# A hand-synchronised kernel for cross-attention plus a quantised feed-forward layer: batch-pipelined attention with the next batch's preparation interleaved, then a two-deep tile pipeline

A Trainium2 kernel in raw Bass, reviewed for correctness before it was run.

## The reference

~~~python
import numpy as np
import jax
import jax.numpy as jnp
def _softmax(x, axis=-1):
    return jax.nn.softmax(x, axis=axis)
def _gelu(x):
    return jax.nn.gelu(x, approximate=True)
def _silu(x):
    return jax.nn.silu(x)
def _sigmoid(x):
    return jax.nn.sigmoid(x)
def _layernorm(x, axis=-1, eps=1e-05):
    m = jnp.mean(x, axis=axis, keepdims=True)
    v = jnp.var(x, axis=axis, keepdims=True)
    return (x - m) / jnp.sqrt(v + eps)
def _scatter_add(tgt, idx, src, axis=0):
    return tgt.at[idx].add(src)
def _segment_sum(src, seg, n):
    return jax.ops.segment_sum(src, seg, n)
kernel_name = 'mk_xattn_ffn_d1_seqx_r4_c9059f'
def setup_inputs(seed: int=0):
    np.random.seed(seed)
    _w = jnp.asarray
    def _rec_inputs():
        import jax
        import jax.numpy as jnp
        _rk = jax.random.key(seed)
        x = 7.22e-05 + 1 * jax.random.normal(jax.random.fold_in(_rk, 1), (8, 256, 512), jnp.float32)
        _lenS = 256 - jax.random.randint(jax.random.fold_in(_rk, 7), (8,), 0, max(1, 256 // 4) + 1, jnp.int32)
        _lenS2 = 256 - jax.random.randint(jax.random.fold_in(_rk, 8), (8,), 0, max(1, 256 // 4) + 1, jnp.int32)
        _ctx_2048P = jax.random.normal(jax.random.fold_in(_rk, 11), (8, 16, 512), jnp.float32)
        _ctx_2048c = jax.random.dirichlet(jax.random.fold_in(_rk, 511), 0.3 * jnp.ones((16,), jnp.float32), (8, 256))
        _ctx_2048t = jnp.einsum('bsk,bkd->bsd', _ctx_2048c, _ctx_2048P)
        _ctx_2048t = _ctx_2048t * jax.lax.rsqrt(jnp.mean(jnp.square(_ctx_2048t)) + 1e-12) * 0.953939
        ctx_2048 = 4.13588e-05 + 0.999923 * (_ctx_2048t + 0.3 * jax.random.normal(jax.random.fold_in(_rk, 611), (8, 256, 512), jnp.float32))
        return (x, ctx_2048)
    x, ctx_2048 = _rec_inputs()
    def _L0_xattn_setup():
        import jax, jax.numpy as jnp
        import numpy as np
        N_HEAD = 8
        ALPHA = 5.0
        EPS = 1e-12
        def _l2norm(x, axis):
            n = jnp.sqrt(jnp.sum(x * x, axis=axis, keepdims=True))
            return x / jnp.maximum(n, EPS)
        key = jax.random.key(seed)
        kq, kk, kv = jax.random.split(key, 3)
        B, D, T = (4, 256, 512)
        q = jax.random.normal(kq, (B, D, T), dtype=jnp.float32)
        k = jax.random.normal(kk, (B, D, T), dtype=jnp.float32)
        v = jax.random.normal(kv, (B, D, T), dtype=jnp.float32)
        return {'q': q, 'k': k, 'v': v}
    _L0_xattn_all = _L0_xattn_setup()
    _L0_xattn_in = {k: v for k, v in _L0_xattn_all.items() if k in ()}
    del _L0_xattn_all
    def _L0_ffn_setup():
        import jax, jax.numpy as jnp
        import numpy as np
        EPS = 1e-05
        def activation_quant(x):
            scale = 127.0 / jnp.clip(jnp.max(jnp.abs(x), axis=-1, keepdims=True), EPS, None)
            return jnp.clip(jnp.round(x * scale), -128.0, 127.0) / scale
        def weight_quant(w):
            scale = 1.0 / jnp.clip(jnp.mean(jnp.abs(w)), EPS, None)
            return jnp.clip(jnp.round(w * scale), -1.0, 1.0) / scale
        def bitlinear(x, w):
            xq = x + jax.lax.stop_gradient(activation_quant(x) - x)
            wq = w + jax.lax.stop_gradient(weight_quant(w) - w)
            return jnp.einsum('bsd,hd->bsh', xq, wq)
        key = jax.random.key(seed)
        k1, k2, k3 = jax.random.split(key, 3)
        B, S, D, H = (4, 512, 512, 2048)
        x = jax.random.normal(k1, (B, S, D), dtype=jnp.float32)
        w1 = jax.random.normal(k2, (H, D), dtype=jnp.float32) * 0.02
        w2 = jax.random.normal(k3, (D, H), dtype=jnp.float32) * 0.02
        return {'x': x, 'w1': w1, 'w2': w2}
    _L0_ffn_all = _L0_ffn_setup()
    _L0_ffn_in = {k: v for k, v in _L0_ffn_all.items() if k in ('w1', 'w2')}
    del _L0_ffn_all
    return {'x': x, 'ctx_2048': ctx_2048, 'L0_ffn_w1': _L0_ffn_in['w1'], 'L0_ffn_w2': _L0_ffn_in['w2']}
def reference(x, ctx_2048, L0_ffn_w1, L0_ffn_w2):
    import jax
    import jax.numpy as jnp
    def _L0_xattn_ref(q, k, v):
        import jax, jax.numpy as jnp
        import numpy as np
        N_HEAD = 8
        ALPHA = 5.0
        EPS = 1e-12
        def _l2norm(x, axis):
            n = jnp.sqrt(jnp.sum(x * x, axis=axis, keepdims=True))
            return x / jnp.maximum(n, EPS)
        B, D, Tq = q.shape
        Tk = k.shape[-1]
        Dv = v.shape[-2]
        h = N_HEAD
        d = D // h
        dv = Dv // h
        qh = q.reshape(B, h, d, Tq)
        kh = k.reshape(B, h, d, Tk)
        vh = v.reshape(B, h, dv, Tk)
        qn = _l2norm(qh, axis=-2)
        kn = _l2norm(kh, axis=-2)
        qk = ALPHA * jnp.einsum('bhdq,bhdk->bhqk', qn, kn)
        sm = jax.nn.softmax(qk, axis=-1)
        out = jnp.einsum('bhqk,bhdk->bhdq', sm, vh)
        return out.reshape(B, Dv, Tq)
    def _L0_ffn_ref(x, w1, w2):
        import jax, jax.numpy as jnp
        import numpy as np
        EPS = 1e-05
        def activation_quant(x):
            scale = 127.0 / jnp.clip(jnp.max(jnp.abs(x), axis=-1, keepdims=True), EPS, None)
            return jnp.clip(jnp.round(x * scale), -128.0, 127.0) / scale
        def weight_quant(w):
            scale = 1.0 / jnp.clip(jnp.mean(jnp.abs(w)), EPS, None)
            return jnp.clip(jnp.round(w * scale), -1.0, 1.0) / scale
        def bitlinear(x, w):
            xq = x + jax.lax.stop_gradient(activation_quant(x) - x)
            wq = w + jax.lax.stop_gradient(weight_quant(w) - w)
            return jnp.einsum('bsd,hd->bsh', xq, wq)
        h = bitlinear(x, w1)
        h = jax.nn.gelu(h, approximate=False)
        return bitlinear(h, w2)
    x = x + _L0_xattn_ref(_layernorm(x, axis=-1), ctx_2048, ctx_2048)
    x = x + _L0_ffn_ref(_layernorm(x, axis=-1), L0_ffn_w1, L0_ffn_w2)
    return x
_drawn_inputs = setup_inputs
def setup_inputs(seed=0):
    import zlib
    import numpy as np
    out = dict(_drawn_inputs(seed))
    spreads = {}
    factors = {}
    for name, (base, spread) in spreads.items():
        noise = np.random.default_rng([zlib.crc32(name.encode()), seed]).standard_normal(out[name].shape)
        drawn = base * np.exp(spread * noise) if base else spread * noise
        out[name] = jnp.asarray(drawn.astype(out[name].dtype))
    for name, factor in factors.items():
        out[name] = (out[name] * factor).astype(out[name].dtype)
    return out
~~~

## The kernel

A first version; none has passed the check yet.

The kernel computes layer norm, eight-head cosine attention over the context, and a ternary-weight, int8-activation feed-forward layer for eight batches, with every semaphore placed by hand. While batch b's scores, exponentials and value products run, the norms and unit vectors of batch b+1 are prepared in the gaps. Two double-bank PSUM slots are shared in alternation between score units and the two head-sum products. Weights are quantised on GpSimd during the attention loop. The feed-forward phase then reuses the attention buffers and transposes its rounded activations as tagged 16-bit patterns.

~~~python
from contextlib import ExitStack
import concourse.bass as bass
from concourse import mybir
P = 128
B, D, T = 8, 256, 512
HEADS, HD = 8, 32
NT = D // P
GH = P // HD
KC = T // P
STEPS = NT * KC
UNITS = 2 * STEPS
F = 2048
TILES = B * NT
FC = F // P
WP = 1024
WPIECES = KC * F // WP
EPS_LN, EPS_Q, EPS_N = 1e-5, 1e-5, 1e-12
ALPHA = 5.0
OPERAND = 2.0 ** 6
LN_SCALE = 2.0 ** 18
ROUND = 1.5 * 2.0 ** 23
TAG = 16384.0
def build(nc, x, ctx, ctx_t, w1_t, w2_t, out):
    f32, bf16, f16, i16 = mybir.dt.float32, mybir.dt.bfloat16, mybir.dt.float16, mybir.dt.int16
    ALU, ACT, AX = mybir.AluOpType, mybir.ActivationFunctionType, mybir.AxisListType
    x_v = x.rearrange("b (t p) n -> p (b t) n", p=P)
    ctx_v = ctx.rearrange("b (t p) n -> b p t n", p=P)
    ctx_t_v = ctx_t.rearrange("b (c p) d -> b p c d", p=P)
    w1_v = w1_t.rearrange("(c p) (h n) -> c h p n", p=P, n=WP)
    w2_v = w2_t.rearrange("(m c p) n -> m p c n", p=P, c=WP // T)
    out_v = out.rearrange("b (t p) n -> (b t) p n", p=P)
    es = ExitStack()
    with es:
        def sb(name, shape, dt):
            return es.enter_context(nc.sbuf_tensor(name, shape, dt))
        def ps(name, shape, dt):
            return es.enter_context(nc.psum_tensor(name, shape, dt))
        def sem(name):
            return es.enter_context(nc.semaphore(name))
        y_all = sb("y_all", [P, TILES, T], f32)
        xq_all = sb("xq_all", [P, TILES, T], bf16)
        xmax = sb("xmax", [P, TILES], f32)
        w1q = sb("w1q", [P, KC * F], bf16)
        w2q = sb("w2q", [P, FC * T], bf16)
        ident = sb("ident", [P, P], bf16)
        ones = sb("ones", [P, HD], f32)
        head_sum = sb("head_sum", [P, P], f32)
        kin = sb("kin", [P, NT, T], f32)
        vin = [sb(f"vin{i}", [P, KC, D], f32) for i in range(2)]
        xn = sb("xn", [P, NT, T], f32)
        sq = [sb(f"sq{s}", [P, NT, T], f32) for s in range(2)]
        msum = [sb(f"msum{s}", [P, NT, T], f32) for s in range(2)]
        rn = [sb(f"rn{s}", [P, NT, T], f32) for s in range(2)]
        parts = sb("parts", [P, 4, NT, T], f16)
        stacks = [sb(f"stacks{i}", [P, 2, GH, NT, T], f16) for i in range(2)]
        probs = [sb(f"probs{i}", [P, GH, T], f32) for i in range(2)]
        rden = sb("rden", [P, T], f32)
        dfix = sb("dfix", [P, T], f32)
        onum = sb("onum", [P, T], f32)
        zrow, zint = onum, dfix
        stats = sb("stats", [P, NT, 6], f32)
        mv = sb("mv", [P, NT, 2], f32)
        ve = sb("ve", [P, NT], f32)
        rs0 = sb("rs0", [P, NT], f32)
        rs1 = sb("rs1", [P, NT], f32)
        stats2 = sb("stats2", [P, 6], f32)
        mv2 = sb("mv2", [P, 2], f32)
        ve2 = sb("ve2", [P, 1], f32)
        rt0 = sb("rt0", [P, 1], f32)
        rt1 = sb("rt1", [P, 1], f32)
        zscale = sb("zscale", [P, 1], f32)
        wraw = sb("wraw", [P, 4, WP], f32)
        wint = sb("wint", [P, WP], f32)
        round_col = sb("round_col", [P, 1], f32)
        wabs = sb("wabs", [P, 2, WPIECES], f32)
        wsum = sb("wsum", [P, 2], f32)
        wtot = sb("wtot", [P, 2], f32)
        wmean = sb("wmean", [P, 2], f32)
        wscale = sb("wscale", [P, 2], f32)
        g_view = stacks[0][:, :, :, :, :].rearrange("p s h t n -> p (s h t n)").bitcast(f32)
        gel = [g_view[:, 0:F], g_view[:, F:2 * F]]
        t_view = stacks[1][:, :, :, :, :].rearrange("p s h t n -> p (s h t n)").bitcast(f32)
        hint = t_view[:, 0:F]
        hint_low = hint.bitcast(bf16).rearrange("p (n two) -> p n two", two=2)[:, :, 0]
        h_view = t_view[:, F:2 * F].bitcast(bf16)
        hqt = [h_view[:, i * F:(i + 1) * F].rearrange("p (c r) -> p c r", r=P) for i in range(2)]
        xqt = [probs[i][:, 0, 0:T // 2].bitcast(bf16).rearrange("p (c r) -> p c r", r=P) for i in range(2)]
        cs1 = sb("cs1", [P, TILES], f32)
        hmaxp = sb("hmaxp", [P, 2], f32)
        hmax = sb("hmax", [P, 1], f32)
        zmax = sb("zmax", [P, 1], f32)
        hsc = sb("hsc", [P, 1], f32)
        cs2 = [sb(f"cs2_{i}", [P, 1], f32) for i in range(2)]
        big = ps("big", [P, 4, T], f32)
        slot = [big[:, 0:2, :], big[:, 2:4, :]]
        acc = ps("acc", [P, 2, T], f32)
        den = ps("den", [P, 2, T], f32)
        xt_ps = acc[:, 0, :]
        out_ps = acc[:, 1, :]
        ht_ps = den[:, :, :].rearrange("p a n -> p (a n)").bitcast(bf16)
        x_in = sem("x_in")
        ctx_in = sem("ctx_in")
        v_in = sem("v_in")
        consts = sem("consts")
        consts_v = sem("consts_v")
        var_ready = sem("var_ready")
        rstd_ready = sem("rstd_ready")
        xn_ready = sem("xn_ready")
        squares_ready = sem("squares_ready")
        sums_ready = sem("sums_ready")
        sums_taken = sem("sums_taken")
        rnorm_ready = sem("rnorm_ready")
        rsq_ready = sem("rsq_ready")
        unit_ready = sem("unit_ready")
        high_ready = sem("high_ready")
        low_ready = sem("low_ready")
        stacked = sem("stacked")
        scores_ready = sem("scores_ready")
        probs_ready = sem("probs_ready")
        probs_used = sem("probs_used")
        rden_ready = sem("rden_ready")
        acc_taken = sem("acc_taken")
        var2_ready = sem("var2_ready")
        rstd2_ready = sem("rstd2_ready")
        act_own = sem("act_own")
        dve_own = sem("dve_own")
        pool_own = sem("pool_own")
        w_in = [sem(f"w_in{i}") for i in range(4)]
        w_summed = sem("w_summed")
        wsum_ready = sem("wsum_ready")
        wtot_ready = sem("wtot_ready")
        wmean_ready = sem("wmean_ready")
        wscale_ready = sem("wscale_ready")
        w_read = sem("w_read")
        w_ready = sem("w_ready")
        yq_ready = sem("yq_ready")
        xt_done = sem("xt_done")
        xqt_ready = sem("xqt_ready")
        h_done = sem("h_done")
        gelu_done = sem("gelu_done")
        hint_ready = sem("hint_ready")
        ht_done = sem("ht_done")
        hqt_ready = sem("hqt_ready")
        out_done = sem("out_done")
        out_ready = sem("out_ready")
        cs_ready = sem("cs_ready")
        stored = sem("stored")
        PAIRS = (B - 2) // 2
        FPAIRS = (TILES - 2) // 2
        def over_batches(eng, body):
            body(0, 0, True, False)
            with eng.Fori(0, PAIRS) as i:
                body(2 * i + 1, 1, False, False)
                body(2 * i + 2, 0, False, False)
            body(B - 1, 1, False, True)
        def over_tiles(eng, body):
            with eng.Fori(0, FPAIRS) as i:
                body(2 * i, 0, 0)
                body(2 * i + 1, 1, 0)
            body(TILES - 2, 0, 1)
            body(TILES - 1, 1, 2)
        class Own:
            def __init__(self, eng, s, base):
                self.eng, self.s, self.n, self.base = eng, s, 0, base
            def add(self, ins):
                self.n += 1
                ins.then_inc(self.s, 1)
            def wait(self):
                self.eng.wait_ge(self.s, self.base + self.n)
        def tile_of(buf, n):
            return buf[:, n, :] if isinstance(n, int) else buf[:, bass.ds(n, 1), :].rearrange("p o n -> p (o n)")
        block = es.enter_context(nc.Block())
        def slots(last):
            order = []
            for step in range(STEPS):
                if step < STEPS - 1 or not last:
                    order += [2 * step + 2, 2 * step + 3]
                if not last and step == 1:
                    order.append("k")
                if not last and step == 3:
                    order.append("q")
            return {0: 0, 1: 1} | {what: n % 2 for n, what in enumerate(order)}
        @block.sync
        def _(sp):
            def load_x(b):
                sp.dma_start(y_all[:, NT * b:NT * b + NT, :], x_v[:, NT * b:NT * b + NT, :]).then_inc(x_in, 16)
            def load_context(b):
                sp.dma_start(kin[:, :, :], ctx_at(b)).then_inc(ctx_in, 16)
            def load_values(b, par):
                sp.dma_start(vin[par][:, :, :], ctx_t_at(b)).then_inc(v_in, 16)
            def ctx_at(b):
                return ctx_v[b] if isinstance(b, int) else ctx_v[bass.ds(b, 1)].rearrange("o p t n -> (o p) t n")
            def ctx_t_at(b):
                return ctx_t_v[b] if isinstance(b, int) else ctx_t_v[bass.ds(b, 1)].rearrange("o p c d -> (o p) c d")
            def stack(b, par):
                sp.wait_ge(high_ready, 2 * b + 2)
                sp.wait_ge(low_ready, 2 * b + 2)
                for h in range(GH):
                    for quad, (qs, ks) in enumerate(((0, 2), (1, 2), (0, 3), (1, 3))):
                        sp.dma_start(stacks[par][HD * quad:HD * quad + HD, :, h, :, :],
                                     parts[HD * h:HD * h + HD, qs:ks + 1:ks - qs, :, :]).then_inc(stacked, 16)
            def load_piece(buf, m, b, half, pair):
                dst = wraw[:, buf, :]
                if m == 0:
                    src = w1_v[pair, half] if isinstance(pair, int) else \
                        w1_v[bass.ds(pair, 1), half].rearrange("o p n -> (o p) n")
                    sp.dma_start(dst, src).then_inc(w_in[buf], 16)
                else:
                    src = w2_v[b] if isinstance(b, int) else w2_v[bass.ds(b, 1)].rearrange("o p c n -> (o p) c n")
                    sp.dma_start(dst.rearrange("p (c n) -> p c n", n=T), src).then_inc(w_in[buf], 16)
            load_x(0)
            load_context(0)
            load_values(0, 0)
            load_x(1)
            for j in range(2 * WPIECES):
                if j == 4:
                    stack(0, 0)
                if j >= 4:
                    sp.wait_ge(w_summed, j - 3)
                load_piece(j % 4, j % 2, j // 2, j // 2 % 2, j // 4)
                if 4 <= j < 4 + B - 2:
                    load_x(j - 2)
            def body(b, par, first, last, pair):
                if first:
                    sp.wait_ge(w_summed, 2 * WPIECES)
                if not last:
                    sp.wait_ge(unit_ready, 2 * b + 2)
                    load_context(b + 1)
                    if not first:
                        sp.wait_ge(probs_used, 2 + STEPS * b)
                    load_values(b + 1, 1 - par)
                sp.wait_ge(w_read, 2 * b + 2)
                for m in range(2):
                    load_piece(2 * par + m, m, b, par, pair)
                if not last:
                    stack(b + 1, 1 - par)
            body(0, 0, True, False, 0)
            with sp.Fori(0, PAIRS) as i:
                body(2 * i + 1, 1, False, False, i)
                body(2 * i + 2, 0, False, False, i + 1)
            body(B - 1, 1, False, True, PAIRS)
            def store(t, par, _):
                sp.wait_ge(out_ready, t + 2)
                if isinstance(t, int):
                    sp.dma_start(out_v[t], y_all[:, t, :]).then_inc(stored, 16)
                else:
                    sp.dma_start(out_v[bass.ds(t, 1)].rearrange("o p n -> (o p) n"), tile_of(y_all, t)).then_inc(stored, 16)
            over_tiles(sp, store)
            sp.wait_ge(stored, 16 * TILES)
        @block.gpsimd
        def _(pool):
            nc.gpsimd.memset(ident[:, :], 0.0).then_inc(consts, 1)
            nc.gpsimd.memset(round_col[:, :], ROUND).then_inc(consts, 1)
            pool.wait_ge(consts, 1)
            nc.gpsimd.affine_select(out=ident[:, :], in_=ident[:, :], compare_op=ALU.not_equal, fill=1.0,
                                    base=0, pattern=[[-1, P]], channel_multiplier=1).then_inc(consts, 1)
            def norms(b):
                for n, s in enumerate((1, 0)):
                    pool.wait_ge(rnorm_ready, 2 * b + n + 1)
                    nc.gpsimd.tensor_tensor(sq[s][:, :, :], rn[s][:, :, :], rn[s][:, :, :],
                                            ALU.mult).then_inc(rsq_ready, 1)
            def lows(b):
                for n, s in enumerate((1, 0)):
                    pool.wait_ge(high_ready, 2 * b + n + 1)
                    nc.gpsimd.tensor_tensor(parts[:, 2 * s + 1, :, :], rn[s][:, :, :], parts[:, 2 * s, :, :],
                                            ALU.subtract).then_inc(low_ready, 1)
            def weights(b, par):
                own = Own(pool, pool_own, 2 * b)
                for m, dst in ((0, w1q), (1, w2q)):
                    pool.wait_ge(w_in[2 * par + m], 8 * (b - par) + 16 * 5)
                    if m == 0:
                        pool.wait_ge(wscale_ready, 1)
                    nc.gpsimd.tensor_scalar(wint[:, :], wraw[:, 2 * par + m, :], wscale[:, m:m + 1], 1.0,
                                            ALU.mult, ALU.min).then_inc(w_read, 1)
                    pool.wait_ge(w_read, 4 + 2 * b + m + 1)
                    own.add(nc.gpsimd.tensor_scalar(wint[:, :], wint[:, :], -1.0, ROUND, ALU.max, ALU.add))
                    own.wait()
                    nc.gpsimd.tensor_tensor(dst[:, bass.ds(WP * b, WP)], wint[:, :],
                                            round_col[:, :].to_broadcast([P, WP]), ALU.subtract).then_inc(w_ready, 1)
                    pool.wait_ge(w_ready, 2 * b + m + 1)
            norms(0)
            lows(0)
            pool.wait_ge(wsum_ready, 1)
            nc.gpsimd.partition_all_reduce(wtot[:, :], wsum[:, :], P, bass.bass_isa.ReduceOp.add).then_inc(wtot_ready, 1)
            def body(b, par, first, last):
                if last:
                    weights(b, par)
                    return
                norms(b + 1)
                weights(b, par)
                lows(b + 1)
            over_batches(pool, body)
        @block.scalar
        def _(act):
            def own_at(base):
                return Own(act, act_own, base)
            def square_k(b):
                act.wait_ge(ctx_in, 16 * (b + 1))
                nc.scalar.activation(sq[1][:, :, :], kin[:, :, :], ACT.Square).then_inc(squares_ready, 1)
            def rstd(b, own):
                act.wait_ge(var_ready, b + 1)
                own.add(nc.scalar.activation(rs0[:, :], ve[:, :], ACT.Ln))
                own.wait()
                nc.scalar.activation(rs0[:, :], rs0[:, :], ACT.Exp, scale=-0.5).then_inc(rstd_ready, 1)
            def square_q(b):
                act.wait_ge(xn_ready, b + 1)
                nc.scalar.activation(sq[0][:, :, :], xn[:, :, :], ACT.Square).then_inc(squares_ready, 1)
            def norm_estimate(b, s, own):
                act.wait_ge(sums_taken, 2 * b + (2 - s))
                own.add(nc.scalar.activation(rn[s][:, :, :], msum[s][:, :, :], ACT.Ln, scale=LN_SCALE))
                own.wait()
                nc.scalar.activation(rn[s][:, :, :], rn[s][:, :, :], ACT.Exp, scale=-0.5).then_inc(rnorm_ready, 1)
            def high(b, s):
                act.wait_ge(unit_ready, 2 * b + (2 - s))
                nc.scalar.activation(parts[:, 2 * s, :, :], rn[s][:, :, :], ACT.Copy).then_inc(high_ready, 1)
            def group_tail(b, g, own):
                act.wait_ge(probs_used, 2 + STEPS * b + KC * (g + 1))
                own.add(nc.scalar.activation(rden[:, :], den[:, g, :], ACT.Ln))
                own.wait()
                nc.scalar.activation(rden[:, :], rden[:, :], ACT.Exp, scale=-1.0).then_inc(rden_ready, 1)
            def rstd2(b, g, own):
                act.wait_ge(var2_ready, NT * b + g + 1)
                own.add(nc.scalar.activation(rt0[:, :], ve2[:, :], ACT.Ln))
                own.wait()
                nc.scalar.activation(rt0[:, :], rt0[:, :], ACT.Exp, scale=-0.5).then_inc(rstd2_ready, 1)
            def prepare_first():
                own = own_at(0)
                square_k(0)
                rstd(0, own)
                square_q(0)
                norm_estimate(0, 1, own)
                norm_estimate(0, 0, own)
                high(0, 1)
                high(0, 0)
            prepare_first()
            def body(b, par, first, last):
                own = own_at(3 if first else 7 * b + 1)
                place = slots(last)
                for s in range(STEPS):
                    if not last:
                        if s == 0:
                            rstd(b + 1, own)
                        if s == 1:
                            square_k(b + 1)
                    if not first:
                        if s == 1:
                            group_tail(b - 1, 1, own)
                        if s == 2:
                            rstd2(b - 1, 1, own)
                    if not last:
                        if s == 2:
                            square_q(b + 1)
                        if s == 3:
                            norm_estimate(b + 1, 1, own)
                        if s == 4:
                            norm_estimate(b + 1, 0, own)
                        if s == 5:
                            high(b + 1, 1)
                    if s == 5:
                        group_tail(b, 0, own)
                    if s == 6:
                        rstd2(b, 0, own)
                    if s == 6 and not last:
                        high(b + 1, 0)
                    act.wait_ge(probs_used, STEPS * b + s + 1)
                    for u in range(2):
                        e = 2 * s + u
                        act.wait_ge(scores_ready, UNITS * b + e + 1)
                        nc.scalar.activation(probs[s % 2][:, 2 * u:2 * u + 2, :], slot[place[e]], ACT.Exp,
                                             scale=ALPHA / OPERAND ** 2).then_inc(probs_ready, 1)
            over_batches(act, body)
            own = own_at(7 * B + 1 - 3)
            group_tail(B - 1, 1, own)
            rstd2(B - 1, 1, own)
            def take_xt(t, par):
                act.wait_ge(xt_done, t + 1)
                nc.scalar.activation(xqt[par][:, :, :], xt_ps.rearrange("p (c r) -> p c r", r=P),
                                     ACT.Copy).then_inc(xqt_ready, 1)
            def gelu(t, par):
                for n in range(4):
                    act.wait_ge(h_done, 4 * t + n + 1)
                    nc.scalar.activation(gel[par][:, bass.ts(n, T)], big[:, n, :], ACT.Gelu,
                                         scale=cs1[:, bass.ds(t, 1)]).then_inc(gelu_done, 1)
            def take_ht(t, par):
                for n in range(4):
                    act.wait_ge(ht_done, 4 * t + n + 1)
                    src = ht_ps[:, n * T:(n + 1) * T].bitcast(i16).rearrange("p (c r) -> p c r", r=P)
                    nc.scalar.activation(hqt[par][:, 4 * n:4 * n + 4, :], src, ACT.Copy,
                                         bias=-TAG).then_inc(hqt_ready, 1)
            take_xt(0, 0)
            take_xt(1, 1)
            act.wait_ge(cs_ready, 1)
            gelu(0, 0)
            def tile(t, par, left):
                if left < 2:
                    gelu(t + 1, 1 - par)
                take_ht(t, par)
                if left < 1:
                    take_xt(t + 2, par)
            over_tiles(act, tile)
        @block.tensor
        def _(pe):
            pe.wait_ge(consts, 3)
            pe.wait_ge(consts_v, 1)
            def sums(b, s, where):
                pe.wait_ge(squares_ready, 2 * b + (2 - s))
                for t in range(NT):
                    mm = nc.tensor.matmul(where[:, t, :], head_sum[:, :], sq[s][:, t, :], start=True, stop=True)
                mm.then_inc(sums_ready, 1)
            def scores(par, step, u, where):
                g, c = step // KC, step % KC
                for j in range(2):
                    h = 2 * u + j
                    mm = nc.tensor.matmul(where[:, j, :], stacks[par][:, 1, h, g, bass.ts(c, P)],
                                          stacks[par][:, 0, h, g, :], start=True, stop=True)
                mm.then_inc(scores_ready, 1)
            def values(b, par, step):
                g, c = step // KC, step % KC
                pe.wait_ge(probs_ready, UNITS * b + 2 * step + 2)
                if c == 0:
                    if g == 0:
                        pe.wait_ge(v_in, 16 * (b + 1))
                    pe.wait_ge(acc_taken, NT * b + g + 1)
                for j in range(GH):
                    h = GH * g + j
                    nc.tensor.matmul(acc[HD * j:HD * j + HD, g, :], vin[par][:, c, HD * h:HD * h + HD],
                                     probs[step % 2][:, j, :], start=(c == 0), stop=(c == KC - 1))
                for j in range(GH):
                    mm = nc.tensor.matmul(den[HD * j:HD * j + HD, g, :], ones[:, :],
                                          probs[step % 2][:, j, :], start=(c == 0), stop=(c == KC - 1))
                mm.then_inc(probs_used, 1)
            sums(0, 1, slot[0])
            sums(0, 0, slot[1])
            pe.wait_ge(stacked, 256)
            for u in range(2):
                pe.wait_ge(sums_taken, u + 1)
                scores(0, 0, u, slot[u])
            def body(b, par, first, last):
                held = {0: ("e", 0), 1: ("e", 1)}
                place = slots(last)
                def next_slot(what):
                    k = place[{1: "k", 2: "q"}[what[1]] if what[0] == "s" else what[1]]
                    kind, n = held[k]
                    if kind == "e":
                        pe.wait_ge(probs_ready, UNITS * b + n + 1)
                    else:
                        pe.wait_ge(sums_taken, 2 * (b + 1) + n)
                    held[k] = what
                    return slot[k]
                for s in range(STEPS):
                    if s < STEPS - 1:
                        for u in range(2):
                            scores(par, s + 1, u, next_slot(("e", 2 * s + 2 + u)))
                    elif not last:
                        pe.wait_ge(stacked, 256 * (b + 2))
                        for u in range(2):
                            scores(1 - par, 0, u, next_slot(("e", UNITS + u)))
                    if not last and s == 1:
                        sums(b + 1, 1, next_slot(("s", 1)))
                    if not last and s == 3:
                        sums(b + 1, 0, next_slot(("s", 2)))
                    values(b, par, s)
            over_batches(pe, body)
            def transpose_x(t):
                pe.wait_ge(yq_ready, t + 1)
                for c in range(KC):
                    mm = nc.tensor.matmul(xt_ps[:, bass.ts(c, P)], xq_all[:, t, bass.ts(c, P)] if isinstance(t, int)
                                          else xq_all[:, bass.ds(t, 1), bass.ts(c, P)].rearrange("p o n -> p (o n)"), ident[:, :],
                                          start=True, stop=True)
                mm.then_inc(xt_done, 1)
            def hidden(t, par, first=False):
                pe.wait_ge(xqt_ready, t + 1)
                for n in range(4):
                    if not first:
                        pe.wait_ge(gelu_done, 4 * t - 4 + n + 1)
                    for c in range(KC):
                        mm = nc.tensor.matmul(big[:, n, :], xqt[par][:, c, :],
                                              w1q[:, c * F + n * T:c * F + (n + 1) * T],
                                              start=(c == 0), stop=(c == KC - 1))
                    mm.then_inc(h_done, 1)
            def transpose_h(t, first=False):
                pe.wait_ge(hint_ready, t + 1)
                for n in range(4):
                    for k in range(4):
                        c = 4 * n + k
                        mm = nc.tensor.transpose(ht_ps[:, bass.ts(c, P)], hint_low[:, bass.ts(c, P)], ident[:, :])
                    mm.then_inc(ht_done, 1)
            def result(t, par):
                for c in range(FC):
                    if c % 4 == 0:
                        pe.wait_ge(hqt_ready, 4 * t + c // 4 + 1)
                    if c == 0:
                        pe.wait_ge(out_ready, t + 1)
                    mm = nc.tensor.matmul(out_ps, hqt[par][:, c, :], w2q[:, bass.ts(c, T)],
                                          start=(c == 0), stop=(c == FC - 1))
                mm.then_inc(out_done, 1)
            pe.wait_ge(acc_taken, 2 + 2 * B)
            transpose_x(0)
            pe.wait_ge(xqt_ready, 1)
            transpose_x(1)
            pe.wait_ge(w_ready, 2 * WPIECES)
            hidden(0, 0, True)
            def tile(t, par, left):
                if left < 2:
                    hidden(t + 1, 1 - par)
                transpose_h(t)
                if left < 1:
                    pe.wait_ge(xqt_ready, t + 2)
                    transpose_x(t + 2)
                result(t, par)
            over_tiles(pe, tile)
        @block.vector
        def _(dve):
            nc.vector.memset(head_sum[:, :], 0.0).then_inc(dve_own, 1)
            dve.wait_ge(dve_own, 1)
            for h, (free, n) in enumerate(((probs_used, 2), (acc_taken, 2), (out_ready, 1), (w_read, 4))):
                nc.vector.memset(head_sum[HD * h:HD * h + HD, HD * h:HD * h + HD], 1.0).then_inc(free, n)
            nc.vector.memset(ones[:, :], 1.0).then_inc(consts_v, 1)
            def row_stats(b, own):
                dve.wait_ge(x_in, 16 * (b + 1))
                for t in range(NT):
                    last = nc.vector.bn_stats(stats[:, t, :], tile_of(y_all, NT * b + t))
                own.add(last)
                own.wait()
                for t in range(NT):
                    last = nc.vector.bn_aggr(mv[:, t, :], stats[:, t, :])
                own.add(last)
                own.wait()
                nc.vector.tensor_scalar(ve[:, :], mv[:, :, 1], EPS_LN, None, ALU.add).then_inc(var_ready, 1)
            def newton_rsqrt(y1, y0, v, own):
                own.add(nc.vector.tensor_tensor(y1, y0, y0, ALU.mult))
                own.wait()
                own.add(nc.vector.scalar_tensor_tensor(out=y1, in0=y1, scalar=-0.5, in1=v, op0=ALU.mult, op1=ALU.mult))
                own.wait()
                own.add(nc.vector.scalar_tensor_tensor(out=y1, in0=y1, scalar=1.5, in1=y0, op0=ALU.add, op1=ALU.mult))
                own.wait()
            def layer_norm(b, own):
                dve.wait_ge(rstd_ready, b + 1)
                newton_rsqrt(rs1[:, :], rs0[:, :], ve[:, :], own)
                for t in range(NT):
                    last = nc.vector.tensor_scalar(xn[:, t, :], tile_of(y_all, NT * b + t), mv[:, t, 0:1],
                                                   rs1[:, t:t + 1], ALU.subtract, ALU.mult)
                last.then_inc(xn_ready, 1)
            def clip_sums(b, s, where):
                dve.wait_ge(sums_ready, 2 * b + (2 - s))
                nc.vector.tensor_scalar(msum[s][:, :, :], where, EPS_N ** 2, None, ALU.max).then_inc(sums_taken, 1)
            def unit(b, s, src, own):
                dve.wait_ge(rsq_ready, 2 * b + (2 - s))
                own.add(nc.vector.scalar_tensor_tensor(out=sq[s][:, :, :], in0=sq[s][:, :, :], scalar=-0.5 * LN_SCALE,
                                                       in1=msum[s][:, :, :], op0=ALU.mult, op1=ALU.mult))
                own.wait()
                own.add(nc.vector.scalar_tensor_tensor(out=rn[s][:, :, :], in0=sq[s][:, :, :], scalar=1.5,
                                                       in1=rn[s][:, :, :], op0=ALU.add, op1=ALU.mult))
                own.wait()
                nc.vector.scalar_tensor_tensor(out=rn[s][:, :, :], in0=rn[s][:, :, :], scalar=OPERAND * LN_SCALE ** 0.5,
                                               in1=src[:, :, :], op0=ALU.mult, op1=ALU.mult).then_inc(unit_ready, 1)
            def group_end(b, g, own):
                n = NT * b + g
                dve.wait_ge(rden_ready, n + 1)
                nc.vector.tensor_tensor(dfix[:, :], den[:, g, :], rden[:, :], ALU.mult)
                nc.vector.tensor_tensor(onum[:, :], acc[:, g, :], rden[:, :], ALU.mult).then_inc(acc_taken, 1)
                dve.wait_ge(acc_taken, n + 3)
                own.add(nc.vector.scalar_tensor_tensor(out=dfix[:, :], in0=dfix[:, :], scalar=2.0, in1=onum[:, :],
                                                       op0=ALU.subtract, op1=ALU.mult))
                own.wait()
                y = tile_of(y_all, n)
                own.add(nc.vector.tensor_tensor(y, y, dfix[:, :], ALU.subtract))
                own.wait()
                own.add(nc.vector.bn_stats(stats2[:, :], y))
                own.wait()
                own.add(nc.vector.bn_aggr(mv2[:, :], stats2[:, :]))
                own.wait()
                nc.vector.tensor_scalar(ve2[:, :], mv2[:, 1:2], EPS_LN, None, ALU.add).then_inc(var2_ready, 1)
            def quantise_rows(b, g, own):
                n = NT * b + g
                dve.wait_ge(rstd2_ready, n + 1)
                newton_rsqrt(rt1[:, :], rt0[:, :], ve2[:, :], own)
                own.add(nc.vector.tensor_scalar(zrow[:, :], tile_of(y_all, n), mv2[:, 0:1], rt1[:, :],
                                                ALU.subtract, ALU.mult))
                own.wait()
                own.add(nc.vector.tensor_reduce(zmax[:, :], zrow[:, :], AX.X, ALU.max, apply_absolute_value=True))
                own.wait()
                own.add(nc.vector.tensor_scalar(zmax[:, :], zmax[:, :], EPS_Q, None, ALU.max))
                own.wait()
                nc.vector.tensor_copy(xmax[:, bass.ds(n, 1)], zmax[:, :])
                own.add(nc.vector.reciprocal(zscale[:, :], zmax[:, :]))
                own.wait()
                own.add(nc.vector.tensor_scalar(zscale[:, :], zscale[:, :], 127.0, None, ALU.mult))
                own.wait()
                own.add(nc.vector.tensor_scalar(zint[:, :], zrow[:, :], zscale[:, :], ROUND, ALU.mult, ALU.add))
                own.wait()
                nc.vector.tensor_scalar(tile_of(xq_all, n), zint[:, :], -ROUND, None, ALU.add).then_inc(yq_ready, 1)
            N_STATS, N_LN, N_UNIT, N_END, N_QUANT = 2, 3, 2, 4, 9
            N_PREPARE = N_STATS + N_LN + 2 * N_UNIT
            N_GROUP = N_END + N_QUANT
            own = Own(dve, dve_own, 1)
            row_stats(0, own)
            layer_norm(0, own)
            clip_sums(0, 1, slot[0])
            clip_sums(0, 0, slot[1])
            unit(0, 1, kin, own)
            unit(0, 0, xn, own)
            assert own.n == N_PREPARE
            for j in range(2 * WPIECES):
                dve.wait_ge(w_in[j % 4], 16 * (j // 4 + 1))
                nc.vector.tensor_reduce(wabs[:, j % 2, j // 2:j // 2 + 1], wraw[:, j % 4, :], AX.X, ALU.add,
                                        apply_absolute_value=True).then_inc(w_summed, 1)
            dve.wait_ge(w_summed, 2 * WPIECES)
            nc.vector.tensor_reduce(wsum[:, :], wabs[:, :, :], AX.X, ALU.add).then_inc(wsum_ready, 1)
            def weight_scales():
                dve.wait_ge(wtot_ready, 1)
                nc.vector.tensor_scalar(wmean[:, :], wtot[:, :], 1.0 / (F * T), EPS_Q, ALU.mult,
                                        ALU.max).then_inc(wmean_ready, 1)
                dve.wait_ge(wmean_ready, 1)
                nc.vector.reciprocal(wscale[:, :], wmean[:, :]).then_inc(wscale_ready, 1)
            def body(b, par, first, last):
                place = slots(last)
                base = 1 + N_PREPARE + ((N_PREPARE + 2 * N_GROUP) * b - (0 if first else N_GROUP))
                own = Own(dve, dve_own, base)
                if not last:
                    row_stats(b + 1, own)
                if first:
                    weight_scales()
                else:
                    group_end(b - 1, 1, own)
                if not last:
                    layer_norm(b + 1, own)
                    clip_sums(b + 1, 1, slot[place["k"]])
                if not first:
                    quantise_rows(b - 1, 1, own)
                if not last:
                    unit(b + 1, 1, kin, own)
                    clip_sums(b + 1, 0, slot[place["q"]])
                    unit(b + 1, 0, xn, own)
                group_end(b, 0, own)
                quantise_rows(b, 0, own)
                assert own.n == (0 if last else N_PREPARE) + (1 if first else 2) * N_GROUP
            over_batches(dve, body)
            done = 1 + N_PREPARE + (N_PREPARE + 2 * N_GROUP) * (B - 1) + N_GROUP
            own = Own(dve, dve_own, done)
            group_end(B - 1, 1, own)
            quantise_rows(B - 1, 1, own)
            dve.wait_ge(yq_ready, TILES)
            nc.vector.tensor_scalar(cs1[:, :], xmax[:, :], wmean[:, 0:1], 1.0 / 127.0, ALU.mult,
                                    ALU.mult).then_inc(cs_ready, 1)
            done += N_GROUP
            def quantise_hidden(t, par, own, first=False):
                for n in range(2):
                    dve.wait_ge(gelu_done, 4 * t + 2 * n + 2)
                    last = nc.vector.tensor_reduce(hmaxp[:, n:n + 1], gel[par][:, bass.ts(n, F // 2)], AX.X, ALU.max,
                                                   apply_absolute_value=True)
                own.add(last)
                own.wait()
                own.add(nc.vector.tensor_scalar(hmax[:, :], hmaxp[:, 0:1], hmaxp[:, 1:2], EPS_Q, ALU.max, ALU.max))
                own.wait()
                nc.vector.tensor_scalar(cs2[par][:, :], hmax[:, :], wmean[:, 1:2], 1.0 / 127.0, ALU.mult, ALU.mult)
                own.add(nc.vector.reciprocal(hsc[:, :], hmax[:, :]))
                own.wait()
                own.add(nc.vector.tensor_scalar(hsc[:, :], hsc[:, :], 127.0, None, ALU.mult))
                own.wait()
                if not first:
                    dve.wait_ge(ht_done, 4 * t)
                nc.vector.tensor_scalar(hint, gel[par], hsc[:, :], ROUND + TAG, ALU.mult, ALU.add).then_inc(hint_ready, 1)
            N_HID = 4
            own = Own(dve, dve_own, done)
            quantise_hidden(0, 0, own, True)
            def tile(t, par, left):
                own = Own(dve, dve_own, done + N_HID * (t + 1))
                if left < 2:
                    quantise_hidden(t + 1, 1 - par, own)
                    assert own.n == N_HID
                dve.wait_ge(out_done, t + 1)
                y = tile_of(y_all, t)
                nc.vector.scalar_tensor_tensor(out=y, in0=out_ps, scalar=cs2[par][:, :], in1=y,
                                               op0=ALU.mult, op1=ALU.add).then_inc(out_ready, 1)
            over_tiles(dve, tile)
_INS = ("x", "ctx", "ctx_t", "w1_t", "w2_t")
def kernel(x, ctx_2048, L0_ffn_w1, L0_ffn_w2):
    import concourse.bacc as bacc
    import numpy as np
    from concourse import mybir as mb
    from concourse.bass_utils import run_bass_kernel_spmd
    x, c = np.asarray(x), np.asarray(ctx_2048)
    w1, w2 = np.asarray(L0_ffn_w1), np.asarray(L0_ffn_w2)
    arrays = dict(zip(_INS, (x, c, np.ascontiguousarray(c.transpose(0, 2, 1)),
                             np.ascontiguousarray(w1.T), np.ascontiguousarray(w2.T))))
    nc = bacc.Bacc("TRN2", target_bir_lowering=False, num_devices=1)
    args = [nc.dram_tensor(f"in_{n}", a.shape, mb.dt.from_np(a.dtype), kind="ExternalInput").ap()
            for n, a in arrays.items()]
    out = nc.dram_tensor("out", x.shape, mb.dt.float32, kind="ExternalOutput").ap()
    build(nc, *args, out)
    r = run_bass_kernel_spmd(nc, [{f"in_{n}": a for n, a in arrays.items()}], core_ids=[0])
    return r.results[0]["out"]
~~~

## The check

The check is the build for the chip, then a run in the instruction-level simulator with its race detector on. The run must end, and the outputs must be finite and agree with the reference within bounds. The ways it can end:

A. it passes
B. a data race: two accesses to the same memory (SBUF, PSUM or DRAM) that nothing orders, a PSUM bank conflict among them
C. a semaphore race: a wait that different increments can meet, or an increment or clear that is not ordered with a wait and can change what the wait sees
D. deadlock or hang: instructions wait on each other for ever, whether the build finds the cycle, the simulator stops, or the run times out
E. NaN or inf turns up in an output or on the way
F. wrong values: finite, but they differ from the reference by more than the check allows
G. a read of memory that was never written or still holds another tile's data, or an access out of bounds
H. the build refuses the kernel: no space, an operand or instruction that the hardware rules do not allow, or a check of the builder such as low-precision accumulation
I. the chip stops the program with an error

## The review, before the run

**Space and layout.** The large SBUF buffers total about 207 KB per partition, within 208 KiB. `big`, `acc` and `den` fill the eight PSUM banks exactly. `w1_v` and `w2_v` pieces land where `hidden` and `result` read them. The quads in `stack` form all four high/low products.

**Own-engine counters.** `prepare_first` adds 3 on ACT, the first body 5 and each middle body 7, so `7 * b + 1` holds and the tail base is 54. DVE reaches 268 before the last group, which equals `done`. Both are safe.

**Buffer reuse in attention.**
- `kin` is reloaded after `unit_ready >= 2b+2`, and `vin` after `probs_used >= 2+8b`.
- `wraw` is reloaded after `w_read >= 2b+2`, with four initial credits.
- `parts`, `rn`, `sq` and `msum` are each covered by a chain through PE or DVE.
- `acc` and `den` are covered by `acc_taken >= n+1`, with two initial credits.

**Score slots, the doubtful place.** For a batch that is not last, `slots` produces the order 2, 3, 4, 5, k, 6, 7, 8, 9, q, 10 and so on, alternating between the slots. Thus k takes slot 0 from unit 4, and q takes slot 1 from unit 8.

Take b = 0. At PE step 1, the k product waits for unit 4, `probs_ready >= 5`, which is ACT's step 2. ACT asks for its result only at step 3, in `norm_estimate(b + 1, 1, own)`. That distance works.

At PE step 3, units 8 and 9 are issued, and then `sums(b + 1, 0, next_slot(("s", 2)))` runs. Here `held[1]` is `("e", 8)`, so PE waits for `probs_ready >= 16*0 + 9`. That increment comes from ACT's first exponential of step 4.

ACT at step 4 first executes `if s == 4: norm_estimate(b + 1, 0, own)`. Its first line is `act.wait_ge(sums_taken, 2 * b + (2 - s))` with b = 1 and s = 0, hence 4. The prologue gave 2 and `clip_sums(1, 1, …)` gives 3. The fourth comes only from `clip_sums(1, 0, …)`, which waits for `sums_ready >= 4`. That is the q product PE has not issued.

The loop is closed: ACT waits for DVE, DVE for PE, and PE for the exponential behind ACT's wait. ACT is in order, no other instruction raises `probs_ready`, and nothing else raises `sums_taken`. The q product is read one step after it is issued, where k is read two steps after. Moving the estimate to step 5 would open the cycle.

No earlier wait prevents reaching this point. Weight sums, `weight_scales`, `load_context(1)`, `square_k(1)`, `square_q(1)` and the k path all complete without it.

**Other suspicions, later or weaker.**
- `ht_ps` puts quarters 0 and 1 in one `den` bank. After the first `ht_done`, ACT reads quarter 0 while PE writes quarter 1 of that bank, with nothing ordering them. The Trainium skill's PSUM page says to guard by bank and quadrant, not by address. This is a real bank conflict, but it lies in the feed-forward phase, after the stall.
- `x_in` and `v_in` are shared by several loads in flight. `wait_ge(x_in, 32)` can be passed while six later x loads also count on the same semaphore. The Trainium skill's DMA page warns of this. A strict detector could report it before the stall.
- `then_inc(free, n)` with n of 2 or 4 on a memset might be refused; nothing shown settles that.

**Feed-forward order.** Apart from the bank sharing, `gel`, `hint`, `hqt`, `xqt` and `out_ps` are ordered by `gelu_done`, `ht_done`, `hqt_ready`, `xqt_ready` and `out_ready`.

**Numerics.** Exponents are bounded by 5. The Newton steps are right. The tag leaves patterns 0x3F81 to 0x407F, all finite normal bf16. No NaN source was found.

**Least trusted place:** `norm_estimate(b + 1, 0, own)` at step 4 against the q slot.

Chances: A 0.01, B 0.04, C 0.06, D 0.82, E 0.01, F 0.01, G 0.01, H 0.04, I 0.00

Forecast: D

## The result

The version failed with a semaphore race.

~~~text
SemaphoreRace: DVE (I-2076) waits for semaphore $100 x_in >= 16, which can be met by SP (I-52) (incremented it to 16) and also by SP (I-55) (incremented it to 32): on hardware the wait may pass after either.
~~~

## The repair

A later version passed the same check. Against the failing version:

~~~diff
--- before.py
+++ after.py
@@ -98,9 +98,9 @@
         xt_ps = acc[:, 0, :]
         out_ps = acc[:, 1, :]
         ht_ps = den[:, :, :].rearrange("p a n -> p (a n)").bitcast(bf16)
-        x_in = sem("x_in")
+        x_in = [sem(f"x_in{i}") for i in range(3)]
         ctx_in = sem("ctx_in")
-        v_in = sem("v_in")
+        v_in = [sem(f"v_in{i}") for i in range(2)]
         consts = sem("consts")
         consts_v = sem("consts_v")
         var_ready = sem("var_ready")
@@ -133,6 +133,7 @@
         wscale_ready = sem("wscale_ready")
         w_read = sem("w_read")
         w_ready = sem("w_ready")
+        passed = sem("passed")
         yq_ready = sem("yq_ready")
         xt_done = sem("xt_done")
         xqt_ready = sem("xqt_ready")
@@ -182,12 +183,12 @@
             return {0: 0, 1: 1} | {what: n % 2 for n, what in enumerate(order)}
         @block.sync
         def _(sp):
-            def load_x(b):
-                sp.dma_start(y_all[:, NT * b:NT * b + NT, :], x_v[:, NT * b:NT * b + NT, :]).then_inc(x_in, 16)
+            def load_x(n, tiles):
+                sp.dma_start(y_all[:, tiles, :], x_v[:, tiles, :]).then_inc(x_in[n], 16)
             def load_context(b):
                 sp.dma_start(kin[:, :, :], ctx_at(b)).then_inc(ctx_in, 16)
             def load_values(b, par):
-                sp.dma_start(vin[par][:, :, :], ctx_t_at(b)).then_inc(v_in, 16)
+                sp.dma_start(vin[par][:, :, :], ctx_t_at(b)).then_inc(v_in[par], 16)
             def ctx_at(b):
                 return ctx_v[b] if isinstance(b, int) else ctx_v[bass.ds(b, 1)].rearrange("o p t n -> (o p) t n")
             def ctx_t_at(b):
@@ -208,18 +209,18 @@
                 else:
                     src = w2_v[b] if isinstance(b, int) else w2_v[bass.ds(b, 1)].rearrange("o p c n -> (o p) c n")
                     sp.dma_start(dst.rearrange("p (c n) -> p c n", n=T), src).then_inc(w_in[buf], 16)
-            load_x(0)
+            load_x(0, slice(0, NT))
             load_context(0)
             load_values(0, 0)
-            load_x(1)
+            load_x(1, slice(NT, 2 * NT))
             for j in range(2 * WPIECES):
                 if j == 4:
                     stack(0, 0)
                 if j >= 4:
                     sp.wait_ge(w_summed, j - 3)
                 load_piece(j % 4, j % 2, j // 2, j // 2 % 2, j // 4)
-                if 4 <= j < 4 + B - 2:
-                    load_x(j - 2)
+                if j == 7:
+                    load_x(2, slice(2 * NT, TILES))
             def body(b, par, first, last, pair):
                 if first:
                     sp.wait_ge(w_summed, 2 * WPIECES)
@@ -270,9 +271,11 @@
                     pool.wait_ge(w_in[2 * par + m], 8 * (b - par) + 16 * 5)
                     if m == 0:
                         pool.wait_ge(wscale_ready, 1)
+                    pool.sem_inc(passed, 1)
                     nc.gpsimd.tensor_scalar(wint[:, :], wraw[:, 2 * par + m, :], wscale[:, m:m + 1], 1.0,
                                             ALU.mult, ALU.min).then_inc(w_read, 1)
                     pool.wait_ge(w_read, 4 + 2 * b + m + 1)
+                    pool.sem_inc(passed, 1)
                     own.add(nc.gpsimd.tensor_scalar(wint[:, :], wint[:, :], -1.0, ROUND, ALU.max, ALU.add))
                     own.wait()
                     nc.gpsimd.tensor_tensor(dst[:, bass.ds(WP * b, WP)], wint[:, :],
@@ -352,7 +355,7 @@
                             square_q(b + 1)
                         if s == 3:
                             norm_estimate(b + 1, 1, own)
-                        if s == 4:
+                        if s == 5:
                             norm_estimate(b + 1, 0, own)
                         if s == 5:
                             high(b + 1, 1)
@@ -360,7 +363,7 @@
                         group_tail(b, 0, own)
                     if s == 6:
                         rstd2(b, 0, own)
-                    if s == 6 and not last:
+                    if s == 7 and not last:
                         high(b + 1, 0)
                     act.wait_ge(probs_used, STEPS * b + s + 1)
                     for u in range(2):
@@ -379,13 +382,14 @@
             def gelu(t, par):
                 for n in range(4):
                     act.wait_ge(h_done, 4 * t + n + 1)
+                    act.sem_inc(passed, 1)
                     nc.scalar.activation(gel[par][:, bass.ts(n, T)], big[:, n, :], ACT.Gelu,
                                          scale=cs1[:, bass.ds(t, 1)]).then_inc(gelu_done, 1)
             def take_ht(t, par):
-                for n in range(4):
-                    act.wait_ge(ht_done, 4 * t + n + 1)
-                    src = ht_ps[:, n * T:(n + 1) * T].bitcast(i16).rearrange("p (c r) -> p c r", r=P)
-                    nc.scalar.activation(hqt[par][:, 4 * n:4 * n + 4, :], src, ACT.Copy,
+                for n in range(2):
+                    act.wait_ge(ht_done, 2 * t + n + 1)
+                    src = ht_ps[:, n * F // 2:(n + 1) * F // 2].bitcast(i16).rearrange("p (c r) -> p c r", r=P)
+                    nc.scalar.activation(hqt[par][:, 8 * n:8 * n + 8, :], src, ACT.Copy,
                                          bias=-TAG).then_inc(hqt_ready, 1)
             take_xt(0, 0)
             take_xt(1, 1)
@@ -419,7 +423,7 @@
                 pe.wait_ge(probs_ready, UNITS * b + 2 * step + 2)
                 if c == 0:
                     if g == 0:
-                        pe.wait_ge(v_in, 16 * (b + 1))
+                        pe.wait_ge(v_in[par], 16 + 8 * (b - par))
                     pe.wait_ge(acc_taken, NT * b + g + 1)
                 for j in range(GH):
                     h = GH * g + j
@@ -480,15 +484,15 @@
                     mm.then_inc(h_done, 1)
             def transpose_h(t, first=False):
                 pe.wait_ge(hint_ready, t + 1)
-                for n in range(4):
-                    for k in range(4):
-                        c = 4 * n + k
+                for n in range(2):
+                    for k in range(8):
+                        c = 8 * n + k
                         mm = nc.tensor.transpose(ht_ps[:, bass.ts(c, P)], hint_low[:, bass.ts(c, P)], ident[:, :])
                     mm.then_inc(ht_done, 1)
             def result(t, par):
                 for c in range(FC):
-                    if c % 4 == 0:
-                        pe.wait_ge(hqt_ready, 4 * t + c // 4 + 1)
+                    if c % 8 == 0:
+                        pe.wait_ge(hqt_ready, 2 * t + c // 8 + 1)
                     if c == 0:
                         pe.wait_ge(out_ready, t + 1)
                     mm = nc.tensor.matmul(out_ps, hqt[par][:, c, :], w2q[:, bass.ts(c, T)],
@@ -517,11 +521,13 @@
                 nc.vector.memset(head_sum[HD * h:HD * h + HD, HD * h:HD * h + HD], 1.0).then_inc(free, n)
             nc.vector.memset(ones[:, :], 1.0).then_inc(consts_v, 1)
             def row_stats(b, own):
-                dve.wait_ge(x_in, 16 * (b + 1))
+                dve.wait_ge(x_in[min(b, 2) if isinstance(b, int) else 2], 16)
+                dve.sem_inc(passed, 1)
                 for t in range(NT):
                     last = nc.vector.bn_stats(stats[:, t, :], tile_of(y_all, NT * b + t))
                 own.add(last)
                 own.wait()
+                dve.sem_inc(passed, 1)
                 for t in range(NT):
                     last = nc.vector.bn_aggr(mv[:, t, :], stats[:, t, :])
                 own.add(last)
@@ -556,6 +562,8 @@
                                                in1=src[:, :, :], op0=ALU.mult, op1=ALU.mult).then_inc(unit_ready, 1)
             def group_end(b, g, own):
                 n = NT * b + g
+                if not isinstance(n, int) or n > 0:
+                    dve.wait_ge(yq_ready, n)
                 dve.wait_ge(rden_ready, n + 1)
                 nc.vector.tensor_tensor(dfix[:, :], den[:, g, :], rden[:, :], ALU.mult)
                 nc.vector.tensor_tensor(onum[:, :], acc[:, g, :], rden[:, :], ALU.mult).then_inc(acc_taken, 1)
@@ -566,8 +574,10 @@
                 y = tile_of(y_all, n)
                 own.add(nc.vector.tensor_tensor(y, y, dfix[:, :], ALU.subtract))
                 own.wait()
+                dve.sem_inc(passed, 1)
                 own.add(nc.vector.bn_stats(stats2[:, :], y))
                 own.wait()
+                dve.sem_inc(passed, 1)
                 own.add(nc.vector.bn_aggr(mv2[:, :], stats2[:, :]))
                 own.wait()
                 nc.vector.tensor_scalar(ve2[:, :], mv2[:, 1:2], EPS_LN, None, ALU.add).then_inc(var2_ready, 1)
@@ -659,7 +669,7 @@
                 own.add(nc.vector.tensor_scalar(hsc[:, :], hsc[:, :], 127.0, None, ALU.mult))
                 own.wait()
                 if not first:
-                    dve.wait_ge(ht_done, 4 * t)
+                    dve.wait_ge(ht_done, 2 * t)
                 nc.vector.tensor_scalar(hint, gel[par], hsc[:, :], ROUND + TAG, ALU.mult, ALU.add).then_inc(hint_ready, 1)
             N_HID = 4
             own = Own(dve, dve_own, done)
~~~

## Which parts matter

Each of these was run through the same check:

- the repair without its part at lines 273 to 363 (from `nc.gpsimd.tensor_scalar(wint[:, :], wraw[:, 2 * par + m, :], wscale[:,`) of the failing version: deadlocked ("DeadlockException: Deadlock detected! / simulate(): machine quiescent with 17 timeline(s) still parked — deadlock: /   core 0 I-111: parked on SemWait { wait: SyncWait { sync_type: semaphore, id: 117, ant_name: Some("high_ready"), wait_mode: sem_ge_imm, wait_value: Some(4), wait_reg: None }, receive_overhead_ns: 0 }")
- the repair without its part at lines 525 to 662 (from `for t in range(NT):`) of the failing version: failed with a data race ("RaceCondition: Single-core race (core 0) / WRITE(dfix) without proper synchronization with prior op READ(dfix) which is DVE instruction #403, but this WRITE is only synchronized with DVE instructions through #402. / Prior Instruction I-2684 : DVE TensorScalarPtr out=[dt.bfloat16@xq_all_set:R[DVE_tmp_2682][[8192, 128], [1, 512]]] in=[dt.float32@dfix_set:[[512, 128], [1, 512]], -12582912] op0=AluOpType.add reverse0=False op1=AluOpType.bypass reverse1=False apply_transpose=False is_tensor_scalar_addr=False is_scalar_tensor_tensor=False is_tensor_tensor_scan")

## Why

**The fault.** All x loads raise one semaphore: `sp.dma_start(y_all[:, NT * b:NT * b + NT, :], ...).then_inc(x_in, 16)`. SP issues `load_x(0)`, `load_context(0)`, `load_values(0, 0)` and `load_x(1)` with no wait between them. Counted from the message, these are I-52, I-53, I-54 and I-55, so I-52 and I-55 are the two x loads.

DVE's first use is `row_stats(0, own)`, which waits `dve.wait_ge(x_in, 16 * (b + 1))`, that is 16. Nothing makes SP hold `load_x(1)` back until that wait has passed. Both loads can therefore be in flight, and a count of 16 does not say which one has landed. The message states this: the wait can be met at 16 by I-52 and at 32 by I-55. The six loads `load_x(j - 2)` raise the same semaphore.

This comes at the start of the kernel, before the attention loop, which fits its being reported ahead of the other faults below.

**What removes it.** `x_in` becomes three semaphores. Batch 0 has `x_in[0]`, batch 1 has `x_in[1]`, and one DMA for `slice(2 * NT, TILES)` has `x_in[2]`. Each gets exactly one increment of 16, and `row_stats` waits for 16 on its own. This is a cure: the count now names one transfer.

`v_in` was also one semaphore for all the values loads. `load_values(1, 1)` follows waits on `w_summed` and `unit_ready`. It is now split by parity. On one parity, the next load waits for `probs_used`, which comes after the earlier load's wait. `ctx_in` stays single: the next context load waits for `unit_ready`, which depends on the previous `ctx_in` wait. Neither split was run alone.

**Other faults in the same version.** The repair without lines 273 to 363 keeps the split semaphores and deadlocks. The code order is as follows.

- In `body(0)`, ACT reaches `if s == 4: norm_estimate(b + 1, 0, own)` before the exponentials of step 4, and waits for `sums_taken >= 4`.
- DVE gives the fourth in `clip_sums(1, 0, ...)`, after waiting for `sums_ready >= 4`.
- PE gives that with the q product in step 3, placed after units 8 and 9 and before `values`. Slot 1 holds unit 8, so PE first waits for `probs_ready >= 9`.
- That increment is ACT's first exponential of step 4, behind ACT's own wait.

The printed timeline, parked on `high_ready` at 4, matches SP in `stack(1, 1)` and is a consequence. Moving the estimate to step 5 opens the cycle. That run also took out the move of `high(b + 1, 0)` to step 7 and two `passed` increments, so it does not show whether those were needed.

The repair without lines 525 to 662 races on `dfix`. `quantise_rows` ends by reading `zint`, which is `dfix`, into `xq_all`. That instruction raises only `yq_ready` and is not counted in `Own`. The next `group_end` overwrites `dfix`; in the last body it follows with no own-wait between. The added `dve.wait_ge(yq_ready, n)` orders the two. That run also took out three `passed` increments and the changed `ht_done` wait in `quantise_hidden`, so it does not show whether those were needed.

The `ht_done` change from four quarters to two halves gives each increment a whole PSUM bank. It was not run alone.

**Not settled.** No wait on `passed` is shown, so those increments order nothing between engines; why they are there is open. What the failing version would report next with only `x_in` split was not run.

## On a chip

Yes, it could do harm: a wait for 16 can be filled partly by the second load's engines, so `bn_stats` could read rows of `y_all` that have not landed and give wrong statistics. By the code, this version would still stop at the step-4 wait cycle before storing any output. The stale read rests on the Trainium skill's DMA page, which reports stale partitions when two transfers in flight share one semaphore and asks for one semaphore per in-flight slot; no run on a chip is shown.

## The review in hindsight

The review named the cause but chose another letter. It wrote that "`x_in` and `v_in` are shared by several loads in flight" and that "A strict detector could report it before the stall", then filed this under "later or weaker" with 0.06 for C.

What failed was the ranking. "No earlier wait prevents reaching this point" is right about blocking, but it asked only whether earlier waits could be satisfied, not whether the race detector would accept them. Its example was `wait_ge(x_in, 32)`. The plainest case is the wait for 16, with `load_x(0)` and `load_x(1)` issued in one prologue before the attention loop. Sorting the open faults by code order would have put C ahead of the step-4 stall.

The deadlock trace was correct, and the run without lines 273 to 363 supports it. The repair also changes the `ht_ps` bank sharing that the review flagged.

It missed the `dfix` race. It checked the totals of the `Own` counters and called them safe, but the last instruction of `quantise_rows` reads `zint` and is not counted there.

## What to carry to other kernels

For every wait on a DMA semaphore, ask whether a transfer beyond those the wait counts can be issued while one of those can still be in flight; if so, give that transfer a semaphore of its own, or hold its issue back until the wait has passed. Here `ctx_in` stays single because the next issue depends on the earlier wait, and `stacked` because its wait counts all sixteen transfers of a batch and the next batch's are issued after that wait. When several faults are found under a race detector, order them by where they occur in the program before saying which shows first. Where buffers are aliased, check that an engine's last read is covered by a wait before its next write, even on the same engine.
